# A change to a kernel

A Trainium2 kernel in raw Bass. Each change is traced through the code before it is run; then its result is given, and at the end why.

## The inputs

From the reference program:

~~~python
kernel_name = 'mk_adaln_d2_jaxref_r8_ebb0d4'
~~~

The reference program's inputs, by name, type and shape:

~~~text
L0_attn_x: float32 [4, 1024, 128]
L0_attn_context: float32 [2, 256, 128]
L0_attn_Wqkvu: float32 [512, 128]
L0_attn_bqkvu: float32 [512]
L0_attn_Wout: float32 [128, 128]
L0_attn_bout: float32 [128]
L0_attn_theta: float32 [16, 1, 8]
L0_attn_ln_w: float32 [128]
L0_attn_ln_b: float32 [128]
L0_ffn_Wg: float32 [128, 8]
L0_ffn_bg: float32 [8]
L0_ffn_W1: float32 [8, 128, 512]
L0_ffn_W2: float32 [8, 128, 512]
L0_ffn_W3: float32 [8, 512, 128]
L0_c: float32 [4, 128]
L0_wmod: float32 [128, 768]
L1_attn_Wq: float32 [128, 1024]
L1_attn_bq: float32 [1024]
L1_attn_Wk: float32 [128, 1024]
L1_attn_bk: float32 [1024]
L1_attn_Wv: float32 [128, 1024]
L1_attn_bv: float32 [1024]
L1_attn_Wo: float32 [1024, 128]
L1_attn_bo: float32 [128]
L1_ffn_router_w: float32 [128, 16]
L1_ffn_wg_r: float32 [16, 128, 32]
L1_ffn_wu_r: float32 [16, 128, 32]
L1_ffn_wd_r: float32 [16, 32, 128]
L1_ffn_wg_s: float32 [2, 128, 64]
L1_ffn_wu_s: float32 [2, 128, 64]
L1_ffn_wd_s: float32 [2, 64, 128]
L1_c: float32 [4, 128]
L1_wmod: float32 [128, 768]
~~~

## The kernel

This version passes the check below. Parts that the changes do not touch are left out, as marked.

~~~python
from contextlib import ExitStack
import numpy as np
import concourse.bass as bass
from concourse import mybir
from concourse.alu_op_type import AluOpType as ALU
ACT = mybir.ActivationFunctionType
F32 = mybir.dt.float32
F32R = mybir.dt.float32r
I32 = mybir.dt.int32
AX = mybir.AxisListType
P = 128
B, T, D = 4, 1024, 128
TB = T // P
NT = B * TB
G4 = 4
NGRP = NT // G4
# ... lines 17 to 20 left out
NSLOT = E0 * CAP
# ... lines 22 to 25 left out
NH, DH = 16, 64
HD = NH * DH
PH = NH // 4
E1, MR = 16, 32
NS, MS = 2, 64
MB = E1 * MR // P
# ... lines 32 to 38 left out
def rows(ap, count):
    p, w = ap.shape
    return ap.unsqueeze(1).to_broadcast([p, count, w])
class Steps:
    def __init__(self, sem):
        self.sem, self.n = sem, 0
    def did(self, ins):
        ins.then_inc(self.sem, 1)
        self.n += 1
        return self.n
# ... lines 49 to 55 left out
class Kernel:
    def __init__(self, nc, ctx, io):
        self.nc, self.ctx, self.io = nc, ctx, io
        self.mem, self.outer = ctx, []
        self.S = Semaphores(nc, ctx)
        self.pe, self.act, self.dve, self.pool, self.sp = nc.tensor, nc.scalar, nc.vector, nc.gpsimd, nc.sync
        self.psum = ctx.enter_context(nc.psum_tensor("psum", [P, 8, 512], F32))
        self.bank = [self.psum[:, i, :] for i in range(8)]
        self.vs = Steps(self.S["vector_step"])
        self.phases = 0
    def sb(self, name, shape, dt=F32):
        return self.mem.enter_context(self.nc.sbuf_tensor(f"sb_{name}", shape, dt))
# ... lines 68 to 79 left out
    def buffers(self):
        nc, io, sb = self.nc, self.io, self.sb
# ... lines 82 to 84 left out
        self.rowsb = sb("rows", [P, io["rows"].shape[1]])
# ... lines 86 to 91 left out
        self.h3T = sb("m_h3t", [P, NT * P])
# ... lines 93 to 95 left out
        for table, tile in ((CONSTS, self.consts), (COLS, self.cols), (ROWS, self.rowsb)):
            at = 0
# ... lines 98 to 101 left out
        self.chosen = nc.dram_tensor("chosen", [2 * NT * P, D], F32).ap()
    def stat_buffers(self, tag, n):
        sb = self.sb
# ... lines 105 to 107 left out
        sb = self.sb
# ... lines 109 to 111 left out
        self.LG = sb("lg", [P, NT, E0])
# ... lines 113 to 131 left out
        self.xn = sb("xn", [P, G4, D])
# ... lines 133 to 148 left out
    def l0_sync(self):
        sp, S, io = self.sp, self.S, self.io
# ... lines 151 to 166 left out
        part = NSLOT // 4
# ... lines 168 to 175 left out
        g, S = self.pool, self.S
# ... lines 177 to 191 left out
    def mod_tensor(self, lay):
        pe, S, bank, w = self.pe, self.S, self.bank, self.wmod[lay]
# ... lines 194 to 205 left out
        for b in range(B):
            first, second = bank[1 + 2 * (b % 2)], bank[(2, 0)[b % 2]]
# ... lines 208 to 214 left out
    def rotation_tensor(self):
        pe, S = self.pe, self.S
        pe.wait_ge(S["dma_consts"], 16)
        for k in range(2):
            pe.wait_ge(S["tok"], k + 1)
            for half in range(2):
                bk = self.bank[5 + half]
# ... lines 222 to 227 left out
        pe, S, bank = self.pe, self.S, self.bank
# ... lines 229 to 234 left out
        pe, S, bank = self.pe, self.S, self.bank
        pe.wait_ge(S["l0_hT"], g + 1)
        for j, bk in ((0, bank[3]), (1, bank[0])):
# ... lines 238 to 249 left out
        pe, S, bank = self.pe, self.S, self.bank
# ... lines 251 to 258 left out
        pe, S, bank = self.pe, self.S, self.bank
# ... lines 260 to 268 left out
        pe, S, bank = self.pe, self.S, self.bank
# ... lines 270 to 275 left out
        pe, S, bank = self.pe, self.S, self.bank
# ... lines 277 to 283 left out
        pe, S, bank = self.pe, self.S, self.bank
# ... lines 285 to 290 left out
        pe, S, bank = self.pe, self.S, self.bank
# ... lines 292 to 296 left out
    def route_tensor(self, b, g):
        pe, S, bank = self.pe, self.S, self.bank
# ... lines 299 to 301 left out
        at, w = 2 * D, TB * E0
# ... lines 303 to 306 left out
        pe, S = self.pe, self.S
# ... lines 308 to 340 left out
    def mod_scalar(self, lay):
        act, S, bank, mT, mB = self.act, self.S, self.bank, self.mT[lay], self.mB[lay]
        act.wait_ge(S["mod_T"], lay + 1)
        act.copy(mT[:], bank[0][:, 0:6 * B].rearrange("p (j b) -> p j b", j=6)).then_inc(S["mod_evT"], 1)
        for b in range(B):
            first, second = bank[1 + 2 * (b % 2)], bank[(2, 0)[b % 2]]
# ... lines 347 to 350 left out
        act, S = self.act, self.S
# ... lines 352 to 360 left out
        act, S = self.act, self.S
# ... lines 362 to 370 left out
        act, S, b = self.act, self.S, g // 2
# ... lines 372 to 376 left out
        act, S = self.act, self.S
# ... lines 378 to 381 left out
        act, S = self.act, self.S
# ... lines 383 to 388 left out
        act, S = self.act, self.S
# ... lines 390 to 397 left out
        act, S = self.act, self.S
# ... lines 399 to 403 left out
        act, S = self.act, self.S
# ... lines 405 to 413 left out
        act, S = self.act, self.S
# ... lines 415 to 418 left out
    def l0_scalar(self):
        act, S, io = self.act, self.S, self.io
# ... lines 421 to 452 left out
        v, vs = self.dve, self.vs
# ... lines 454 to 466 left out
    def stats(self, tiles, buf, at):
        v, vs = self.dve, self.vs
        st, mv, y, _, _, nm = buf
# ... lines 470 to 477 left out
    def mod_vector_first(self, lay):
        v, S = self.dve, self.S
        v.wait_ge(S["sc"], 1)
        v.wait_ge(S["mod_B"], lay * B)
        v.tensor_copy(self.scB[:], self.sc[:, lay, :].unsqueeze(2).to_broadcast([P, B, P])).then_inc(S["mod_scB"], 1)
    def mod_vector(self, lay):
        v, S, vs, mT, mB = self.dve, self.S, self.vs, self.mT[lay], self.mB[lay]
# ... lines 485 to 501 left out
        v, S, vs, th, cnt, r = self.dve, self.S, self.vs, self.th, self.cnt, self.tokT[1]
# ... lines 503 to 511 left out
        for part, src in ((C1, th), (C2, r), (C3, r)):
# ... lines 513 to 524 left out
    def l0_stats(self, b):
        v, S = self.dve, self.S
        v.wait_ge(S[f"dma_x{b}"], 16)
        at = slice(b * TB, (b + 1) * TB)
        self.stats([self.X[:, n, :] for n in range(b * TB, (b + 1) * TB)], self.stA, at).then_inc(S["ln1"], 1)
    def keys_biased(self, g):
        v, S = self.dve, self.S
        for j, bk in ((0, self.bank[3]), (1, self.bank[0])):
# ... lines 533 to 535 left out
            v.tensor_tensor(self.kv[:, 2 * j:2 * j + 2, :], bk.rearrange("p (a b) -> p a b", a=2),
                            rows(self.c["bkv"], 2), ALU.add).then_inc(S["l0_kvadd"], 1)
    def keys_rotated(self, g):
        v, S, half = self.dve, self.S, g % 2
# ... lines 540 to 545 left out
        v, S, b = self.dve, self.S, g // 2
# ... lines 547 to 554 left out
    def state_closed(self, b):
        v, S = self.dve, self.S
        v.wait_ge(S["l0_kva"], 2 * b + 2)
        v.wait_ge(S["l0_omm"], 2 * b)
        v.tensor_tensor(self.KVm[:], self.KVa[:], rows(self.c["headmask"], 2), ALU.mult).then_inc(S["l0_kvm"], 1)
    def out_weights(self, b):
        v, S, g = self.dve, self.S, self.gate[0, 2][:, b, :]
# ... lines 562 to 569 left out
        v, S, half = self.dve, self.S, g % 2
# ... lines 571 to 579 left out
        v, S = self.dve, self.S
# ... lines 581 to 585 left out
        v, S = self.dve, self.S
# ... lines 587 to 589 left out
    def output_added(self, g):
        v, S, bank = self.dve, self.S, self.bank
# ... lines 592 to 595 left out
        v.tensor_tensor(xs, xs, rows(self.gbo[:], G4), ALU.add).then_inc(S["l0_x"], 1)
    def input_stats(self, g):
        v, S = self.dve, self.S
        v.wait_ge(S["l0_x"], g + 1)
        v.wait_ge(S["l0_hn"], g)
        self.stats([self.X[:, g * G4 + i, :] for i in range(G4)], self.stC, slice(0, G4)).then_inc(S["ln3"], 1)
    def input_modulated(self, g):
        v, S, vs, b = self.dve, self.S, self.vs, g // 2
# ... lines 604 to 606 left out
        v.tensor_tensor(self.hm[:], self.hm[:], rows(self.mB[0][:, b, 3, :], G4), ALU.add).then_inc(S["l0_h2"], 1)
    def input_gated(self, g):
        v, S, bank = self.dve, self.S, self.bank
        v.wait_ge(S["l0_lgmm"], g + 1)
        v.tensor_tensor(self.LG[:, g * G4:(g + 1) * G4, :], bank[4][:, 0:G4 * E0].rearrange("p (a b) -> p a b", a=G4),
                        rows(self.c["bg"], G4), ALU.add).then_inc(S["l0_lg"], 1)
    def top2(self, buf, lg, oh, n, e, iota, top, first=None):
        v, vs = self.dve, self.vs
# ... lines 615 to 637 left out
        v, S = self.dve, self.S
# ... lines 639 to 644 left out
    def route_slots(self, b):
        v, S, vs = self.dve, self.S, self.vs
        bt = slice(b * TB, (b + 1) * TB)
        oh, seq, wk, pre, sf, sv, cum = self.oh, self.seq, self.rwk, self.pre, self.sf, self.sv, self.cum
        at, w = 2 * D, TB * E0
# ... lines 650 to 691 left out
        v, S, vs = self.dve, self.S, self.vs
# ... lines 693 to 744 left out
        sb = self.sb
# ... lines 746 to 756 left out
    def experts_sync(self):
        sp, S, io = self.sp, self.S, self.io
        def load_weights(e):
            i = e % 2
            sp.dma_start(self.w12[:, i, 0, :], io["w1"][e]).then_inc(S[f"dma_e_w{i}"], 16)
            sp.dma_start(self.w12[:, i, 1, :], io["w2"][e]).then_inc(S[f"dma_e_w{i}"], 16)
# ... lines 763 to 773 left out
        sp.dma_start(self.raw_kv[:], io["wkv1"]).then_inc(S["dma_wkv1"], 16)
        sp.dma_start(self.raw_gu[:], io["wgu"]).then_inc(S["dma_wgu"], 16)
        sp.dma_start(self.raw_q[:].rearrange("p h d -> p (h d)"), io["wq1"]).then_inc(S["dma_wq1"], 16)
        self.load_wo(0)
        self.load_wo(1)
        sp.dma_start(self.csQ[:].rearrange("p k t -> p (k t)"), io["csq"].to_broadcast([P, 2 * T])
# ... lines 780 to 786 stand in the diff
        for e in range(E0):
# ... lines 788 to 796 left out
    def experts_gpsimd(self):
        g, S = self.pool, self.S
        g.wait_ge(S["dma_zeroed"], 2 * B * 16)
        for e in range(E0):
            g.wait_ge(S["e_row"], e + 1)
            g.wait_ge(S["e_y"], e + 1)
            for a in range(ST):
                g.indirect_dma_start(out=self.chosen, out_offset=bass.IndirectOffsetOnAxis(
                    ap=self.row[:, e % 2, a:a + 1], axis=0), in_=self.ey[:, e % 2, a, :], in_offset=None,
                    bounds_check=2 * NT * P - 1, oob_is_err=False).then_inc(S[f"dma_e_y{e % 2}"], 16)
    def slots_tensor(self, e):
        pe, S, bank, i = self.pe, self.S, self.bank, e % 2
        pe.wait_ge(S[f"dma_e_x{i}"], 16 * (e // 2 + 1))
        pe.wait_ge(S["e_xT"], e)
        for a in range(ST):
            bk, col = (6, a) if a < 4 else (7, 0)
            ins = pe.transpose(bank[bk][:, col * P:(col + 1) * P], self.xe[:, i, a, 0:D], self.c["ident"])
        ins.then_inc(S["e_tr"], 1)
    def experts_tensor(self):
        pe, S, bank = self.pe, self.S, self.bank
        three = ((0, 0), (0, 1), (1, 0))
        self.slots_tensor(0)
        for e in range(E0):
# ... lines 820 to 837 left out
            for a in range(ST):
                bk, col = (4, a) if a < 4 else (5, 0)
# ... lines 840 to 843 left out
    def weights_scalar(self, e, m):
        act, S, i = self.act, self.S, e % 2
# ... lines 846 to 849 left out
        act.copy(self.ews[:, i, 0, :, cols], self.w12[:, i, :, cols]).then_inc(S["e_wh"], 1)
    def weights_vector(self, e, m):
        v, S, i = self.dve, self.S, e % 2
# ... lines 853 to 856 left out
    def experts_scalar(self):
        act, S, bank = self.act, self.S, self.bank
# ... lines 859 to 863 left out
        for e in range(E0):
            for m in range(NB):
# ... lines 866 to 873 left out
                if e and m % 2 == 0:
                    for name, hi, raw, _ in split[:1]:
                        act.wait_ge(S[f"dma_{name}"], 16)
                        act.copy(hi, raw).then_inc(S["w_high"], 1)
# ... lines 878 to 895 left out
        v, S, vs, i = self.dve, self.S, self.vs, e % 2
# ... lines 897 to 911 left out
        v, S, vs, bank = self.dve, self.S, self.vs, self.bank
# ... lines 913 to 942 left out
    def l1_weights(self):
        sb = self.sb
        self.Wkv = [sb(f"wkv{k}", [P, 2, HD], F32R) for k in range(2)]
# ... lines 946 to 952 stand in the diff
    def l1_buffers(self):
        sb = self.sb
# ... lines 955 to 963 stand in the diff
        self.Kb = twice("kb", [P, 2 * PH, DH])
# ... lines 965 to 973 stand in the diff
        self.xn1 = sb("a_xn", [P, G4, D])
        self.st1, self.st3 = (self.stat_buffers(f"s{x}", G4) for x in "13")
    def l1_sync(self):
        sp, S, io = self.sp, self.S, self.io
        rows_of = self.chosen.rearrange("(k n p) d -> p k n d", k=2, p=P)
        for i in range(2):
# ... lines 980 to 992 stand in the diff
    def keys_tensor(self, i, kv):
        pe, S, n, h = self.pe, self.S, i // 2, i % 2
        hs, at = self.hs1[(n // G4) % 2], (n % G4) * P
# ... lines 996 to 1001 left out
        for k, (part, ws) in enumerate(((0, 0), (1, 0), (0, 1))):
            ins = pe.matmul(self.bank[0], hs[:, part, at:at + P], self.Wkv[ws][:, h, w], start=(k == 0), stop=(k == 2))
        ins.then_inc(S["c_V" if kv else "c_K"], 1)
    def keys_turned1(self, i, xadd, h1, h3, lg):
# ... lines 1006 to 1011 stand in the diff
                               self.Kb[i % 2][:, 2 * j:2 * j + 2, :].rearrange("p h d -> p (h d)"), self.c["ident"])
        ins.then_inc(S["c_KT"], 1)
    def bank1_read(self, xadd, h1, h3, lg):
        pe, S = self.pe, self.S
        pe.wait_ge(S["c_x"], xadd)
# ... lines 1017 to 1027 stand in the diff
        ins.then_inc(S["c_Q"], 1)
# ... lines 1029 to 1121 stand in the diff
                            start=True, stop=True)
        ins.then_inc(S["c_lgmm"], 1)
    def l1_tensor(self):
        pe, S = self.pe, self.S
        steps = 2 * NT
# ... lines 1127 to 1134 stand in the diff
        for i in range(-2, steps + 1):
            if known(i + 2):
                self.keys_tensor(i + 2, 0)
# ... lines 1138 to 1169 stand in the diff
        act.wait_ge(S["c_S"], max(0, i - 1))
        act.activation(self.KT[i % 2][:].rearrange("p j t -> p (j t)"), self.bank[1], ACT.Relu
                       ).then_inc(S["c_KTc"], 1)
    def queries_scalar(self, m, j, bk):
# ... lines 1174 to 1201 stand in the diff
        act.wait_ge(S["c_ln" + sem], m + 1)
        act.wait_ge(S["c_xT1"], turned1)
# ... lines 1204 to 1209 left out
        act, S, b = self.act, self.S, m // 2
# ... lines 1211 to 1219 left out
        act, S, b = self.act, self.S, m // 2
# ... lines 1221 to 1223 left out
    def l1_scalar(self):
        S = self.S
        steps = 2 * NT
        known = lambda i: 0 <= i < steps
# ... lines 1228 to 1231 left out
        self.tiles_normed(1, self.xn1, self.st1, "1", 1, 0)
        for i in range(-2, steps + 1):
# ... lines 1234 to 1244 stand in the diff
                self.tiles_normed(i // 8 + 2, self.xn1, self.st1, "1", i // 8 + 2, max(0, i // 8 - 1))
            if known(i) and i % 8 == 6 and i >= 8:
                self.tiles_normed(i // 8 - 1, self.xn1, self.st3, "3", min(NGRP, i // 8 + 3), i // 8 - 1)
            if known(i) and i % 8 == 7 and i >= 8:
                self.tiles_scaled3(i // 8 - 1)
# ... lines 1250 to 1256 stand in the diff
            eng.tensor_tensor(G[:, k, :, :], G[:, k, :, :], self.w0[k][:, at].unsqueeze(2).to_broadcast([P, G4, D]),
                              ALU.mult).then_inc(S["c_mix"], 1)
        eng.wait_ge(S["c_mix"], 4 * m + 2)
        eng.tensor_tensor(G[:, 0, :, :], G[:, 0, :, :], G[:, 1, :, :], ALU.add).then_inc(S["c_mix"], 1)
# ... lines 1261 to 1264 left out
        eng.tensor_tensor(self.X[:, at, :], self.X[:, at, :], G[:, 0, :, :], ALU.add).then_inc(S["c_mixed"], 1)
    def stats_parts(self, m, stats, sem, ready):
        v, S, vs = self.dve, self.S, self.vs
        st, mv, y, h, t, nm = stats
# ... lines 1269 to 1297 left out
        S, hs = self.S, self.hs1[m % 2]
        eng.wait_ge(S["c_h1"], m + 1)
        eng.tensor_tensor(hs[:, 1, :], self.hT1[:], hs[:, 0, :].bitcast(F32), ALU.subtract).then_inc(S["c_hl"], 1)
    def keys_vector(self, i):
# ... lines 1302 to 1308 stand in the diff
        v, S, h = self.dve, self.S, i % 2
        v.wait_ge(S["c_V"], i + 1)
# ... lines 1311 to 1313 left out
                        ).then_inc(S["c_Va"], 1)
    def scores_vector(self, i):
# ... lines 1316 to 1347 stand in the diff
        v.wait_ge(S["c_Y"], n + 1)
        v.wait_ge(S["c_xb"], n // G4 + 1)
        v.tensor_tensor(x, self.bank[1][:, 0:D], x, ALU.add).then_inc(S["c_x"], 1)
    def logits_vector(self, m):
        v, S = self.dve, self.S
        v.wait_ge(S["c_lgmm"], m + 1)
        v.tensor_copy(self.lg1[:, m * G4:(m + 1) * G4, :].rearrange("p n e -> p (n e)"), self.bank[1][:, 0:G4 * E1]
                      ).then_inc(S["c_lg"], 1)
    def l1_vector(self):
        v, S, vs = self.dve, self.S, self.vs
        steps = 2 * NT
        known = lambda i: 0 <= i < steps
# ... lines 1360 to 1368 left out
        for i in range(-2, steps + 1):
            if i >= 0 and i % 8 == 2 and i // 8 + 2 < NGRP:
                parts = self.stats_parts(i // 8 + 2, self.st1, "1", ("c_mixed", i // 8 + 3))
            if i >= 8 and i % 8 == 4:
                some(parts, 30)
                parts = self.stats_parts(i // 8 - 1, self.st3, "3", ("c_x", 4 * (i // 8)))
            if i % 8 == 0 and i >= 16:
# ... lines 1376 to 1383 stand in the diff
            if known(i + 2):
# ... lines 1385 to 1412 stand in the diff
        g.wait_ge(S["c_xn1"], m + 1)
        g.tensor_tensor(self.X[:, at, :], self.X[:, at, :], rows(self.gbo1[:, b, :], G4), ALU.add
                        ).then_inc(S["c_xb"], 1)
    def gate_out(self, b):
        g, S = self.pool, self.S
# ... lines 1418 to 1420 left out
    def l1_gpsimd(self):
        g, S = self.pool, self.S
        steps = 2 * NT
# ... lines 1424 to 1430 stand in the diff
        self.gate_out(1)
# ... lines 1432 to 1434 left out
        for i in range(-2, steps):
# ... lines 1436 to 1443 left out
            if i in (25, 41):
# ... lines 1445 to 1450 stand in the diff
        self.hs3 = each("hs", [P, 2, G4 * P], F32R)
        self.hd3 = each("hd", [P, MB + 1, G4 * P])
# ... lines 1453 to 1462 left out
        pe, S, bank, hs, k = self.pe, self.S, self.bank, self.hs3[gi % 2], j % 2
# ... lines 1464 to 1472 left out
        pe, S = self.pe, self.S
# ... lines 1474 to 1478 left out
    def comb_tensor(self, q):
        pe, S = self.pe, self.S
        bk = self.bank[6 + q % 2]
# ... lines 1482 to 1488 left out
    def down_tensor(self, gi):
        pe, S, bank, hd = self.pe, self.S, self.bank, self.hd3[gi % 2]
        pe.wait_ge(S["m_hc"], MB * (gi + 1))
        pe.wait_ge(S["m_h"], (MB + 1) * (gi + 1))
        pe.wait_ge(S["m_y"], gi)
        pe.wait_ge(S["m_ct"], NGRP)
        for t in range(G4):
            for blk in range(MB + 1):
                ins = pe.matmul(bank[6][:, t * P:(t + 1) * P], hd[:, blk, t * P:(t + 1) * P], self.Wd[:, blk, :],
                                start=(blk == 0), stop=(blk == MB))
# ... lines 1499 to 1505 stand in the diff
        for blk in range(MB):
# ... lines 1507 to 1518 left out
        act, S, k = self.act, self.S, j % 2
# ... lines 1520 to 1523 left out
    def split_scalar(self, gi):
        act, S = self.act, self.S
        act.wait_ge(S["m_up"], (MB + 1) * max(0, gi - 1))
        act.copy(self.hs3[gi % 2][:, 0, :], self.h3T[:, gi * G4 * P:(gi + 1) * G4 * P]).then_inc(S["m_hh"], 1)
    def comb_scalar(self, q):
        act, S = self.act, self.S
# ... lines 1530 to 1533 left out
        act, S = self.act, self.S
# ... lines 1535 to 1549 left out
        v, S, k = self.dve, self.S, j % 2
# ... lines 1551 to 1556 left out
    def weight_vector(self, gi, blk, k):
        v, S, hd = self.dve, self.S, self.hd3[gi % 2][:, blk, :]
        v.wait_ge(S["m_h"], gi * (MB + 1) + blk + 2)
        v.wait_ge(S["m_ce"], gi * MB + blk + 1)
        v.tensor_tensor(hd, self.bank[4 + k], hd, ALU.mult).then_inc(S["m_hc"], 1)
    def split_vector(self, gi):
        v, S, hs = self.dve, self.S, self.hs3[gi % 2]
# ... lines 1564 to 1566 left out
    def down_vector(self, gi):
        v, S, vs = self.dve, self.S, self.vs
# ... lines 1569 to 1571 left out
        v.tensor_tensor(self.yo[:], self.bank[6].rearrange("p (n d) -> p n d", d=D),
                        rows(self.gate[1, 5][:, b, :], G4), ALU.mult).then_inc(S["m_y"], 1)
        v.wait_ge(S["m_y"], gi + 1)
        x = self.X[:, n0:n0 + G4, :]
# ... lines 1576 to 1583 stand in the diff
        k = vs.did(v.tensor_tensor(self.dl1[:], self.lg1[:], self.top1[0][:].unsqueeze(2).to_broadcast([P, NT, E1]),
                                   ALU.subtract))
# ... lines 1586 to 1591 stand in the diff
        k = vs.did(v.scalar_tensor_tensor(z[:], z[:], 1e-9, w2[:], ALU.mult, ALU.add))
# ... lines 1593 to 1608 left out
    def moe_vector(self):
# ... lines 1610 to 1625 left out
                    self.split_vector(gi + 1)
# ... lines 1627 to 1632 stand in the diff
            sp.dma_start(out[:, gi * G4:(gi + 1) * G4, :], self.X[:, gi * G4:(gi + 1) * G4, :]
# ... lines 1634 to 1672 left out
def build(nc, io):
# ... lines 1674 to 1680 stand in the diff
def layout(i):
    f = {k: np.asarray(a) for k, a in i.items()}
# ... lines 1683 to 1685 left out
    consts = np.concatenate([
        j[:, None] + P * np.arange(NT)[None, :], np.eye(P), (j[:, None] // 8 == j[None, :] // 8), (j[:, None] <= j[None, :]), np.ones((P, P)),
# ... lines 1688 to 1694 stand in the diff
    cols = np.concatenate([
        f["L0_c"].T, f["L1_c"].T, bqkvu[0:D, None], bqkvu[3 * D:, None], f["L0_attn_ln_w"][:, None],
# ... lines 1697 to 1700 left out
    return {
        "x": f["L0_attn_x"], "cols": cols, "consts": consts, "rows": rws,
        "wmod0": f["L0_wmod"], "wmod1": f["L1_wmod"], "w0": f["L0_attn_Wqkvu"].T, "wo0": f["L0_attn_Wout"].T,
        "csq": np.concatenate([cs, sn])[None, :].astype(np.float32),
# ... lines 1705 to 1711 stand in the diff
        "wd": np.concatenate([f["L1_ffn_wd_r"].reshape(E1 * MR, D), f["L1_ffn_wd_s"].reshape(NS * MS, D)]),
# ... lines 1713 to 1716 left out
def kernel(**inputs):
# ... lines 1718 to 1720 left out
    arrays, io = {}, {}
    for name, a in layout(inputs).items():
        arrays[f"in_{name}"] = np.ascontiguousarray(a)
        io[name] = nc.dram_tensor(f"in_{name}", a.shape, mybir.dt.from_np(a.dtype), kind="ExternalInput").ap()
    io["out"] = nc.dram_tensor("out", (B, T, D), F32, kind="ExternalOutput").ap()
# ... lines 1726 to 1728 left out
~~~

## The check

Each version is built for the chip and then run in the instruction-level simulator with its race detector on. The run must end, and the outputs must be finite and agree with the reference within bounds. A version can fail by a data race, a semaphore race, a deadlock, NaN or inf, wrong values, a read of memory that it has not written, or a refusal by the build. The simulator fills memory that was never written with NaN and refuses most reads of bytes that still belong to an earlier tile.

## Change 1, to the kernel above

~~~diff
--- before.py
+++ after.py
@@ -780,7 +780,6 @@
                      ).then_inc(S["dma_l1"], 16)
         sp.dma_start(self.Wr[:], io["wr"]).then_inc(S["dma_l1"], 16)
         sp.dma_start(self.Wd[:], io["wd"].rearrange("(m p) d -> p m d", p=P)).then_inc(S["dma_l1"], 16)
-        sp.dma_start(self.ex_in[:], io["expand"]).then_inc(S["dma_l1"], 16)
         sp.wait_ge(S["dma_dispatched"], 2 * NT * 16)
         load_slots(0)
         load_slots(1)
@@ -946,7 +945,6 @@
         self.Wgus = [sb(f"wgus{k}", [P, 2, (MB + 1) * P], F32R) for k in range(2)]
         self.Wd = sb("m_wd", [P, MB + 1, D])
         self.Wr = sb("m_wr", [P, E1])
-        self.ex_in = sb("m_ex0", [2 * E1, MB * P])
         self.Wq = [sb(f"a_wq{k}", [P, 2, HD // 2], F32R) for k in range(2)]
         self.Wog = [sb(f"a_wo{k}", [P, HD // P, D]) for k in range(2)]
         self.csQ = sb("a_csq", [P, 2, T])
@@ -955,9 +953,11 @@
         self.lg1 = sb("m_lg", [P, NT, E1])
         self.phase()
         twice = lambda name, shape, dt=F32, count=2: [sb(f"a_{name}{i}", shape, dt) for i in range(count)]
-        self.G = twice("g", [P, 2, G4, D])
+        self.G = sb("a_g", [P, 2, G4, D])
+        self.G1 = self.h3T[:, 2048:2048 + 2 * G4 * D].rearrange("p (k a d) -> p k a d", k=2, d=D)
         self.gbo1 = self.rowsb[:, 0:B * D].rearrange("p (b d) -> p b d", b=B)
-        self.state = sb("a_state", [P, NH // 2, 2, DH + 1])
+        self.state = twice("state", [P, PH, 2, DH + 1], F32, 3)
+        self.mid = sb("a_mid", [P, PH, 2, DH + 1])
         room = self.H2[:].rearrange("p n d -> p (n d)")[:, 0:NH // 2 * G4 * P]
         self.Qp = [sb("a_qp", [P, NH // 2, G4 * P])[:], room.rearrange("p (j t) -> p j t", j=NH // 2)]
         self.Qr = twice("qr", [P, 2, PH, P])
@@ -965,9 +965,9 @@
         self.Kr = twice("kr", [P, 2, 2 * PH, DH])
         self.Va = twice("va", [P, 2 * PH, DH + 1], F32, 3)
         self.KT = twice("kt", [P, PH, P])
-        self.Sm = sb("a_sm", [P, 2, PH, P])
+        self.Sm = sb("a_sm", [P, 2, PH, DH])
         self.den = sb("a_den", [P, 2, PH])
-        self.O = sb("a_o", [P, 2 * PH, DH])
+        self.O = sb("a_o", [P, 2, PH, DH])
         self.oT1 = sb("a_ot", [P, HD // P, P])
         self.hT1 = sb("a_ht", [P, G4 * P])
         self.hs1 = twice("hs", [P, 2, G4 * P], F32R)
@@ -980,13 +980,15 @@
             sp.wait_ge(S[f"dma_e_y{i}"], 16 * ST * E0 // 2)
         for m in range(NGRP):
             if m >= 2:
-                sp.wait_ge(S["c_mixed"], m - 1)
+                sp.wait_ge(S["c_mixed"], 1 if m == 2 else m)
             for k in range(2):
-                sp.dma_start(self.G[m % 2][:, k, :, :], rows_of[:, k, m * G4:(m + 1) * G4, :]
+                sp.dma_start(self.rows_of(m)[:, k, :, :], rows_of[:, k, m * G4:(m + 1) * G4, :]
                              ).then_inc(S[f"dma_g{m % 2}"], 16)
             if m in (4, 6):
                 sp.wait_ge(S["c_Y"], TB * (m // 2 - 1))
                 self.load_wo(m // 2)
+    def rows_of(self, m):
+        return self.G1 if m == 1 else self.G[:]
     def load_wo(self, b):
         self.sp.dma_start(self.Wog[b % 2][:], self.io["wo1"].rearrange("(m p) d -> p m d", p=P)
                           ).then_inc(self.S[f"dma_wo1_{b % 2}"], 16)
@@ -1006,6 +1008,7 @@
         pe, S = self.pe, self.S
         pe.wait_ge(S["c_Kb"], i + 1)
         pe.wait_ge(S["c_KTc"], i)
+        pe.wait_ge(S["c_state"], max(0, 2 * i - 1))
         self.bank1_read(xadd, h1, h3, lg)
         for j in range(PH):
             ins = pe.transpose(self.bank[1][:, j * P:(j + 1) * P],
@@ -1017,11 +1020,11 @@
         pe.wait_ge(S["c_h1"], h1)
         pe.wait_ge(S["c_h3"], h3)
         pe.wait_ge(S["c_lg"], lg)
-    def queries_block(self, m, j, bk, queries, states):
+    def queries_block(self, m, j, bk, queries, scores):
         pe, S, hs = self.pe, self.S, self.hs1[m % 2]
         pe.wait_ge(S["c_hl"], m + 1)
         pe.wait_ge(S["c_Qp"], queries)
-        pe.wait_ge(S["c_state"], states)
+        pe.wait_ge(S["c_Sm"], scores)
         for k, (ws, part) in enumerate(((0, 0), (0, 1), (1, 0))):
             ins = pe.matmul(self.bank[bk], self.Wq[ws][:, j // PH, (j % PH) * P:(j % PH + 1) * P], hs[:, part, :], start=(k == 0),
                             stop=(k == 2))
@@ -1029,93 +1032,104 @@
     def outputs_turned(self, i):
         pe, S = self.pe, self.S
         pe.wait_ge(S["c_On"], i + 1)
-        pe.wait_ge(S["c_state"], self.updates(i + 1))
-        pe.wait_ge(S["c_OTc"], i)
-        if i == 0:
-            pe.wait_ge(S["c_Qp"], 8)
-        for j in range(PH):
-            ins = pe.transpose(self.bank[6][:, j * P:(j + 1) * P],
-                               self.O[:, 2 * j:2 * j + 2, :].rearrange("p h d -> p (h d)"), self.c["ident"])
+        pe.wait_ge(S["c_Sm"], i + 1)
+        for q in range(2):
+            for x in range(2):
+                at = (2 * q + x) * P
+                ins = pe.transpose(self.bank[3][:, at:at + P],
+                                   self.O[:, q, 2 * x:2 * x + 2, :].rearrange("p j d -> p (j d)"), self.c["ident"])
         ins.then_inc(S["c_OT"], 1)
     def scores_tensor(self, i):
         pe, S, h, at = self.pe, self.S, i % 2, (i // 2) % G4 * P
         KT, Qp = self.KT[i % 2], self.Qp[(i // 8) % 2]
         pe.wait_ge(S["c_KTc"], i + 1)
-        pe.wait_ge(S["c_Qp"], 8 * (i // 8) + 4 * (h + 1))
-        pe.wait_ge(S["c_Sm"], i)
+        pe.wait_ge(S["c_Qp"], max(8 * (i // 8) + 4 * (h + 1), min(8 * NGRP, i + 9)))
+        pe.wait_ge(S["c_OTc"], i)
         for j in range(PH):
-            for r in range(2):
-                for q in range(2):
-                    p = slice(q * DH, (q + 1) * DH)
-                    ins = pe.matmul(self.bank[2 + q][r * DH:(r + 1) * DH, j * P:(j + 1) * P],
-                                    KT[p, j, r * DH:(r + 1) * DH], Qp[p, PH * h + j, at:at + P],
-                                    start=True, stop=True)
+            for q in range(2):
+                for r in range(2):
+                    p, t = slice(q * DH, (q + 1) * DH), slice(r * DH, (r + 1) * DH)
+                    ins = pe.matmul(self.bank[2 + q][t, j * DH:(j + 1) * DH], KT[p, j, t],
+                                    Qp[p, PH * h + j, at + r * DH:at + (r + 1) * DH], start=True, stop=True)
         ins.then_inc(S["c_S"], 1)
     def inter_tensor(self, i):
-        pe, S, h = self.pe, self.S, i % 2
-        Qr = self.Qr[i % 2]
+        pe, S, first = self.pe, self.S, (i // 2) % TB == 0
+        Qr, states = self.Qr[i % 2], (self.state[i % 3], self.mid)
         pe.wait_ge(S["c_On"], i)
-        if (i // 2) % TB == 0:
-            return
-        pe.wait_ge(S["c_Qr"], self.inters(i + 1))
-        pe.wait_ge(S["c_state"], self.updates(i - 1))
+        pe.wait_ge(S["c_Qr"], i + 1)
+        pe.wait_ge(S["c_state"], 2 * i + 2)
         for j in range(PH):
             for k in range(2):
-                for r in range(2):
+                for r in range(1 if first else 0, 2):
                     for q in range(2):
-                        p = slice(q * DH, (q + 1) * DH)
-                        ins = pe.matmul(self.bank[4 + q][r * DH:(r + 1) * DH, j * 65:(j + 1) * 65],
-                                        Qr[p, k, j, r * DH:(r + 1) * DH], self.state[p, PH * h + j, k, :],
+                        p, c = slice(q * DH, (q + 1) * DH), r ^ q
+                        ins = pe.matmul(self.bank[4 + q][c * DH:(c + 1) * DH, j * 65:(j + 1) * 65],
+                                        Qr[p, k, j, r * DH:(r + 1) * DH], states[r][p, j, k, :],
                                         start=(j == 0 and k == 0), stop=False, skip_group_check=True)
         ins.then_inc(S["c_inter"], 1)
-    def update_tensor(self, i):
-        pe, S = self.pe, self.S
+    def update_tensor(self, i, xadd, h1, h3, lg):
+        pe, S, last = self.pe, self.S, (i // 2) % TB == TB - 1
         Kr, Va = self.Kr[i % 2], self.Va[i % 3]
         pe.wait_ge(S["c_Va"], i + 1)
-        if (i // 2) % TB == TB - 1:
-            return
-        pe.wait_ge(S["c_Kr"], self.updates(i + 1))
-        pe.wait_ge(S["c_OTc"], i)
-        pe.wait_ge(S["c_Qp"], min(8 * NGRP, i + 9))
-        for j in range(PH):
+        pe.wait_ge(S["c_Kr"], i + 1)
+        pe.wait_ge(S["c_state"], 2 * i)
+        pe.wait_ge(S["c_KTc"], min(2 * NT, i + 1))
+        self.bank1_read(xadd, h1, h3, lg)
+        if i == 0:
+            pe.wait_ge(S["c_Qp"], 8)
+        for s in range(PH):
             for k in range(2):
-                for q in range(2):
-                    at = (j % 2) * 130 + k * 65
-                    ins = pe.matmul(self.bank[6 + j // 2][q * DH:(q + 1) * DH, at:at + 65], Kr[:, k, 2 * j + q, :],
-                                    Va[:, 2 * j + q, :], start=True, stop=True)
+                for r in range(2):
+                    if last and r == 1:
+                        continue
+                    j, t = (s + 3 * r) % PH, slice(r * DH, (r + 1) * DH)
+                    bk, at = (6 + r, j * 130 + k * 65) if j < 3 else (1, r * 130 + k * 65)
+                    if not last and (j, r, k) == (3, 0, 0):
+                        pe.wait_ge(S["c_U4"], i + 1 - 2 * (i // (2 * TB)))
+                    for q in range(2):
+                        ins = pe.matmul(self.bank[bk][q * DH:(q + 1) * DH, at:at + 65], Kr[t, k, 2 * j + q, :],
+                                        Va[t, 2 * j + q, :], start=True, stop=True)
+                    if (j, r, k) == (3, 1, 1):
+                        ins.then_inc(S["c_U4"], 1)
         ins.then_inc(S["c_U"], 1)
     def intra_tensor(self, i):
         pe, S, first = self.pe, self.S, (i // 2) % TB == 0
         Va = self.Va[i % 3]
         pe.wait_ge(S["c_Sm"], i + 1)
+        pe.wait_ge(S["c_inter"], i + 1)
         for j in range(PH):
             for q in range(2):
                 for r in range(2):
-                    ins = pe.matmul(self.bank[4 + q][r * DH:(r + 1) * DH, j * 65:(j + 1) * 65],
-                                    self.Sm[:, q, j, r * DH:(r + 1) * DH], Va[:, 2 * j + q, :],
-                                    start=(first and j == 0), stop=True, skip_group_check=True)
+                    t, c = slice(r * DH, (r + 1) * DH), r ^ q
+                    ins = pe.matmul(self.bank[4 + q][c * DH:(c + 1) * DH, j * 65:(j + 1) * 65], self.Sm[t, q, j, :],
+                                    Va[t, 2 * j + q, :], start=(first and r == 0 and j == 0), stop=True,
+                                    skip_group_check=True)
         ins.then_inc(S["c_I"], 1)
     def output1_tensor(self, n, h1, h3, lg):
         pe, S, b = self.pe, self.S, n // TB
         pe.wait_ge(S["c_OTc"], 2 * n + 2)
         pe.wait_ge(S["c_KTc"], min(2 * NT, 2 * n + 4))
+        pe.wait_ge(S["c_state"], min(4 * NT, 4 * n + 5))
         pe.wait_ge(S["c_Wog"], b + 1)
         self.bank1_read(n, h1, h3, lg)
         for m in range(HD // P):
             ins = pe.matmul(self.bank[1][:, 0:D], self.oT1[:, m, :], self.Wog[b % 2][:, m, :], start=(m == 0),
                             stop=(m == HD // P - 1))
         ins.then_inc(S["c_Y"], 1)
-    def tiles_turned(self, xn, sem, m, KT, xadd, h1, h3, lg):
+    def tiles_turned(self, xn, sem, m, KT, states, xadd, h1, h3, lg):
         pe, S = self.pe, self.S
         pe.wait_ge(S[sem], m + 1)
         pe.wait_ge(S["c_KTc"], KT)
+        pe.wait_ge(S["c_state"], states)
         self.bank1_read(xadd, h1, h3, lg)
         for t in range(G4):
             ins = pe.transpose(self.bank[1][:, t * P:(t + 1) * P], xn[:, t, :], self.c["ident"])
         ins.then_inc(S["c_xT" + sem[-1]], 1)
-    def logits_tensor(self, m):
+    def logits_tensor(self, m, xadd, states):
         pe, S = self.pe, self.S
         pe.wait_ge(S["c_h3"], m + 1)
+        pe.wait_ge(S["c_x"], xadd)
+        pe.wait_ge(S["c_state"], states)
         for t in range(G4):
             n = m * G4 + t
             ins = pe.matmul(self.bank[1][:, t * E1:(t + 1) * E1], self.h3T[:, n * P:(n + 1) * P], self.Wr[:],
@@ -1127,8 +1141,8 @@
         known = lambda i: 0 <= i < steps
         xadd = h1 = h3 = lg = 0
         pe.wait_ge(S["c_setup"], 3)
-        pe.wait_ge(S["dma_l1"], 4 * 16)
-        self.tiles_turned(self.xn1, "c_xn1", 0, 0, 0, 0, 0, 0)
+        pe.wait_ge(S["dma_l1"], 3 * 16)
+        self.tiles_turned(self.xn1, "c_xn1", 0, 0, 0, 0, 0, 0, 0)
         h1 += 1
         for j in range(8):
             self.queries_block(0, j, 6 + j % 2, max(0, j - 1), 0)
@@ -1138,32 +1152,34 @@
             if known(i + 1):
                 self.keys_turned1(i + 1, xadd, h1, h3, lg)
             if 0 <= i and i // 8 + 1 < NGRP:
-                self.queries_block(i // 8 + 1, i % 8, 7, i + 8, self.updates(i))
+                self.queries_block(i // 8 + 1, i % 8, 2, i + 8, i)
             if known(i - 1):
                 self.outputs_turned(i - 1)
             if known(i + 2):
                 self.keys_tensor(i + 2, 1)
             if i == -1 or (known(i) and i % 8 == 5 and i // 8 + 2 < NGRP):
                 m = i // 8 + 2
-                self.tiles_turned(self.xn1, "c_xn1", m, min(steps, i + 2), xadd, h1, h3, lg)
+                self.tiles_turned(self.xn1, "c_xn1", m, min(steps, i + 2), max(0, 2 * i + 1), xadd, h1, h3, lg)
                 h1 += 1
             if known(i) and i % 8 == 7 and i >= 8:
                 m = i // 8 - 1
-                self.tiles_turned(self.xn1, "c_xn3", m, min(steps, i + 2), xadd, h1, h3, lg)
+                self.tiles_turned(self.xn1, "c_xn3", m, min(steps, i + 2), max(0, 2 * i + 1), xadd, h1, h3, lg)
                 h3 += 1
-            if known(i):
-                self.scores_tensor(i)
-                self.inter_tensor(i)
-                self.update_tensor(i)
-                self.intra_tensor(i)
             if i >= 2 and i % 2 == 0:
                 self.output1_tensor((i - 2) // 2, h1, h3, lg)
                 xadd += 1
             if known(i) and i % 8 == 7 and i >= 8:
-                self.logits_tensor(i // 8 - 1)
+                self.logits_tensor(i // 8 - 1, xadd, 2 * i + 1)
                 lg += 1
-        self.tiles_turned(self.xn1, "c_xn3", NGRP - 1, steps, xadd, h1, h3, lg)
-        self.logits_tensor(NGRP - 1)
+            if known(i):
+                self.scores_tensor(i)
+                self.inter_tensor(i)
+            if known(i + 1):
+                self.update_tensor(i + 1, xadd, h1, h3, lg)
+            if known(i):
+                self.intra_tensor(i)
+        self.tiles_turned(self.xn1, "c_xn3", NGRP - 1, steps, 2 * steps, xadd, h1, h3, lg)
+        self.logits_tensor(NGRP - 1, xadd, 2 * steps)
     def keys_scalar(self, i):
         act, S = self.act, self.S
         act.wait_ge(S["c_KT"], i + 1)
@@ -1174,28 +1190,25 @@
         act, S = self.act, self.S
         act.wait_ge(S["c_Q"], 8 * m + j + 1)
         act.wait_ge(S["c_S"], max(0, 8 * (m - 1)))
-        act.wait_ge(S["c_Qr"], self.inters(8 * (m - 1)))
+        act.wait_ge(S["c_Qr"], max(0, 8 * (m - 1)))
         act.activation(self.Qp[m % 2][:, j, :], self.bank[bk], ACT.Relu, bias=self.c["bq1"][:, j:j + 1]
                        ).then_inc(S["c_Qp"], 1)
     def outputs_scalar(self, i):
         act, S, h = self.act, self.S, i % 2
         act.wait_ge(S["c_OT"], i + 1)
         act.wait_ge(S["c_Y"], i // 2)
-        act.copy(self.oT1[:, PH * h:PH * (h + 1), :].rearrange("p j t -> p (j t)"), self.bank[6]
-                 ).then_inc(S["c_OTc"], 1)
+        out, got = self.oT1[:, PH * h:PH * (h + 1), :], self.bank[3].rearrange("p (m t) -> p m t", t=P)
+        act.copy(out[:, 0:2, :], got[:, 0:2, :])
+        act.copy(out[:, 2:4, 0:DH], got[:, 2:4, DH:P])
+        act.copy(out[:, 2:4, DH:P], got[:, 2:4, 0:DH]).then_inc(S["c_OTc"], 1)
     def keys_rotated1(self, i):
         act, S, n = self.act, self.S, i // 2
-        if n % TB == TB - 1:
-            return
         act.wait_ge(S["c_Kb"], i + 1)
-        act.wait_ge(S["c_U"], self.updates(i - 1))
+        act.wait_ge(S["c_U"], max(0, i - 1))
         for k in range(2):
             ins = act.activation(self.Kr[i % 2][:, k, :, :], self.Kb[i % 2][:], ACT.Relu,
                                  scale=self.c[("cos1", "sin1")[k]][:, n:n + 1])
         ins.then_inc(S["c_Kr"], 1)
-    def updates(self, i):
-        i = max(0, i)
-        return i - sum(1 for x in range(i) if (x // 2) % TB == TB - 1)
     def tiles_normed(self, m, xn, stats, sem, turned1, turned3):
         act, S = self.act, self.S
         _, _, y, _, _, nm = stats
@@ -1234,11 +1247,11 @@
             if known(i + 1):
                 self.keys_scalar(i + 1)
             if 0 <= i and i // 8 + 1 < NGRP:
-                self.queries_scalar(i // 8 + 1, i % 8, 7)
+                self.queries_scalar(i // 8 + 1, i % 8, 2)
             if known(i - 1):
                 self.outputs_scalar(i - 1)
-            if known(i + 1):
-                self.keys_rotated1(i + 1)
+            if known(i + 2):
+                self.keys_rotated1(i + 2)
             if i == -1 or (known(i) and i % 8 == 5 and i // 8 + 2 < NGRP):
                 self.tiles_scaled1(i // 8 + 2)
             if known(i) and i % 8 == 4 and i // 8 + 2 < NGRP:
@@ -1250,7 +1263,7 @@
         self.tiles_normed(NGRP - 1, self.xn1, self.st3, "3", NGRP, NGRP - 1)
         self.tiles_scaled3(NGRP - 1)
     def mix(self, eng, m):
-        S, G, b = self.S, self.G[m % 2], m // 2
+        S, G, b = self.S, self.rows_of(m), m // 2
         at = slice(m * G4, (m + 1) * G4)
         eng.wait_ge(S[f"dma_g{m % 2}"], 32 * (m // 2 + 1))
         for k in range(2):
@@ -1302,7 +1315,7 @@
         v, S, h = self.dve, self.S, i % 2
         v.wait_ge(S["c_K"], i + 1)
         v.wait_ge(S["c_KT"], max(0, i - 1))
-        v.wait_ge(S["c_Kr"], self.updates(i - 1))
+        v.wait_ge(S["c_Kr"], max(0, i - 1))
         v.tensor_tensor(self.Kb[i % 2][:].rearrange("p h d -> p (h d)"), self.bank[0],
                         self.c["bk1"][:, h * 512:(h + 1) * 512], ALU.add).then_inc(S["c_Kb"], 1)
     def values_vector(self, i):
@@ -1316,32 +1329,41 @@
         v, S = self.dve, self.S
         v.wait_ge(S["c_S"], i + 1)
         v.wait_ge(S["c_I"], i)
-        v.tensor_tensor(self.Sm[:].rearrange("p q j t -> p (q j) t"),
-                        self.psum[:, 2:4, :].rearrange("p q (j t) -> p (q j) t", t=P),
-                        rows(self.c["cosmask"], 2 * PH), ALU.mult).then_inc(S["c_Sm"], 1)
+        v.tensor_tensor(self.Sm[:], self.psum[:, 2:4, 0:PH * DH].rearrange("p q (j t) -> p q j t", t=DH),
+                        self.c["cosmask"].unsqueeze(1).unsqueeze(1).to_broadcast([P, 2, PH, DH]), ALU.mult
+                        ).then_inc(S["c_Sm"], 1)
     def state_vector(self, i):
-        v, S, h, c = self.dve, self.S, i % 2, (i // 2) % TB
-        if c == TB - 1:
+        v, S, vs, c = self.dve, self.S, self.vs, (i // 2) % TB
+        three = lambda buf: buf[:, 0:3, :, :].rearrange("p j k d -> p (j k d)")
+        fourth = lambda buf: buf[:, 3, :, :].rearrange("p k d -> p (k d)")
+        state, mid, new = self.state[i % 3], self.mid, self.state[(i + 2) % 3]
+        last = c == TB - 1
+        v.wait_ge(S["c_U"], i + 1)
+        for part, u in ((fourth, self.bank[1][:, 0:130]), (three, self.bank[6][:, 0:390])):
+            if c == 0:
+                ins = v.tensor_copy(part(mid), u)
+            else:
+                ins = v.tensor_tensor(part(mid), u, part(state), ALU.add)
+            if last:
+                ins.then_inc(S["c_state"], 1)
+            else:
+                k = vs.did(ins)
+        if last:
             return
-        v.wait_ge(S["c_U"], self.updates(i + 1))
-        st = self.state[:, PH * h:PH * (h + 1), :, :].rearrange("p (x j) k d -> p x (j k d)", x=2)
-        u = self.psum[:, 6:8, 0:260]
-        if c == 0:
-            v.tensor_copy(st, u).then_inc(S["c_state"], 1)
-        else:
-            v.wait_ge(S["c_state"], self.updates(i))
-            v.tensor_tensor(st, u, st, ALU.add).then_inc(S["c_state"], 1)
+        v.wait_ge(vs.sem, k)
+        v.tensor_tensor(fourth(new), self.bank[1][:, 130:260], fourth(mid), ALU.add).then_inc(S["c_state"], 1)
+        v.tensor_tensor(three(new), self.bank[7][:, 0:390], three(mid), ALU.add).then_inc(S["c_state"], 1)
     def outputs_vector(self, i):
         v, S, vs = self.dve, self.S, self.vs
-        o = self.psum[:, 4:6, 0:260].rearrange("p q (j d) -> p q j d", d=65)
+        o = self.psum[:, 4:6, 0:260].rearrange("p r (x d) -> p r x d", d=65)
         v.wait_ge(S["c_I"], i + 1)
         k = vs.did(v.tensor_scalar(self.den[:], o[:, :, :, DH], 1e-6, None, ALU.max))
         v.wait_ge(vs.sem, k)
         k = vs.did(v.reciprocal(self.den[:], self.den[:]))
         v.wait_ge(vs.sem, k)
         v.wait_ge(S["c_OT"], i)
-        v.tensor_tensor(self.O[:].rearrange("p (j q) d -> p q j d", q=2), o[:, :, :, 0:DH],
-                        self.den[:].unsqueeze(3).to_broadcast([P, 2, PH, DH]), ALU.mult).then_inc(S["c_On"], 1)
+        v.tensor_tensor(self.O[:], o[:, :, :, 0:DH], self.den[:].unsqueeze(3).to_broadcast([P, 2, PH, DH]), ALU.mult
+                        ).then_inc(S["c_On"], 1)
     def output1_vector(self, n):
         v, S = self.dve, self.S
         x = self.X[:, n, :]
@@ -1376,8 +1398,6 @@
                 self.logits_vector(i // 8 - 2)
             if known(i - 1):
                 self.outputs_vector(i - 1)
-            if i >= 3 and i % 2 == 1:
-                self.output1_vector((i - 3) // 2)
             if known(i + 2):
                 self.keys_vector(i + 2)
             some(parts, 2)
@@ -1385,28 +1405,26 @@
                 self.values_vector(i + 2)
             if i == -1:
                 self.low_part(v, 1)
+            if i >= 2 and i % 2 == 0:
+                self.output1_vector((i - 2) // 2)
             if known(i):
                 self.scores_vector(i)
             some(parts, 2)
-            if known(i):
-                self.state_vector(i)
-        self.output1_vector(NT - 1)
+            if known(i + 1):
+                self.state_vector(i + 1)
         some(self.stats_parts(NGRP - 1, self.st3, "3", ("c_x", NT)), 30)
         self.logits_vector(NGRP - 1)
     def queries_gpsimd(self, i):
         g, S, h, n = self.pool, self.S, i % 2, i // 2
         c = n % TB
-        if c == 0:
-            return
+        t = slice(DH if c == 0 else 0, P)
         g.wait_ge(S["c_Qp"], 8 * (i // 8) + 4 * (h + 1))
-        g.wait_ge(S["c_inter"], self.inters(i - 1))
-        qp = self.Qp[(i // 8) % 2][:, PH * h:PH * (h + 1), (n % G4) * P:(n % G4 + 1) * P]
+        g.wait_ge(S["c_inter"], max(0, i - 1))
+        qp = self.Qp[(i // 8) % 2][:, PH * h:PH * (h + 1), (n % G4) * P + t.start:(n % G4 + 1) * P]
         for k in range(2):
-            ins = g.tensor_tensor(self.Qr[i % 2][:, k, :, :], qp, rows(self.csQ[:, k, c * P:(c + 1) * P], PH), ALU.mult)
+            ins = g.tensor_tensor(self.Qr[i % 2][:, k, :, t], qp, rows(self.csQ[:, k, c * P + t.start:(c + 1) * P], PH),
+                                  ALU.mult)
         ins.then_inc(S["c_Qr"], 1)
-    def inters(self, i):
-        i = max(0, i)
-        return i - sum(1 for x in range(i) if (x // 2) % TB == 0)
     def bias_added(self, m):
         g, S, b = self.pool, self.S, m // 2
         at = slice(m * G4, (m + 1) * G4)
@@ -1424,7 +1442,7 @@
         known = lambda i: 0 <= i < steps
         for va in self.Va:
             g.memset(va[:, :, DH], 1.0).then_inc(S["c_setup"], 1)
-        g.wait_ge(S["dma_l1"], 4 * 16)
+        g.wait_ge(S["dma_l1"], 3 * 16)
         g.wait_ge(S["dma_rows1"], 16)
         g.tensor_tensor(self.gbo1, rows(self.c["bo1"], B), self.gate[1, 2][:], ALU.mult).then_inc(S["c_setup"], 1)
         self.gate_out(0)
@@ -1445,6 +1463,7 @@
                 self.gate_out((i + 7) // 16)
     def moe_buffers(self):
         sb = self.sb
+        self.ex_in = sb("m_ex0", [2 * E1, MB * P])
         self.ex = sb("m_ex", [2 * E1, MB * P], F32R)
         each = lambda name, shape, dt=F32: [sb(f"m_{name}{i}", shape, dt) for i in range(2)]
         self.sg3 = each("sg", [P, G4 * P])
@@ -1499,7 +1518,7 @@
         ins.then_inc(S["m_down"], 1)
     def moe_tensor(self):
         pe, S = self.pe, self.S
-        pe.wait_ge(S["dma_l1"], 4 * 16)
+        pe.wait_ge(S["dma_l1"], 3 * 16)
         for j in range(MB + 1):
             self.gate_up_tensor(0, j)
         self.comb_tensor(0)
@@ -1576,8 +1595,6 @@
         v.tensor_tensor(x, x, self.yo[:], ALU.add).then_inc(S["m_x"], 1)
     def weights1_vector(self):
         v, S, vs = self.dve, self.S, self.vs
-        v.wait_ge(S["dma_l1"], 4 * 16)
-        v.tensor_copy(self.ex[:], self.ex_in[:])
         v.wait_ge(S["c_lg"], NGRP)
         self.top2(self.t1, self.lg1[:], [o[:] for o in self.oh1], NT, E1, self.c["iota16"],
                   [t[:] for t in self.top1])
@@ -1586,6 +1603,8 @@
         v.tensor_tensor(self.w2[:], self.top1[1][:], self.top1[0][:], ALU.subtract).then_inc(S["m_d2"], 1)
     def weights2_vector(self):
         v, S, vs, z, w1, w2, cm = self.dve, self.S, self.vs, self.z1, self.w1, self.w2, self.cm1
+        v.wait_ge(S["dma_l1"], 4 * 16)
+        v.tensor_copy(self.ex[:], self.ex_in[:])
         v.wait_ge(S["m_exp"], 1)
         k = vs.did(v.tensor_reduce(z[:], self.dl1[:], AX.X, ALU.add))
         v.wait_ge(vs.sem, k)
@@ -1627,6 +1646,7 @@
         self.down_vector(NGRP - 1)
     def moe_sync(self):
         sp, S = self.sp, self.S
+        sp.dma_start(self.ex_in[:], self.io["expand"]).then_inc(S["dma_l1"], 16)
         out = self.io["out"].rearrange("b (c p) d -> p (b c) d", p=P)
         for gi in range(NGRP):
             sp.wait_ge(S["m_x"], gi + 1)
@@ -1674,7 +1694,7 @@
     with ExitStack() as ctx:
         Kernel(nc, ctx, io).build()
 CONSTS = [("token", NT), ("ident", P), ("headmask", P), ("upto", P), ("ones", P), ("pos", TB), ("iota8", E0), ("iota16", E1),
-          ("cos1", NT), ("sin1", NT), ("cosmask", P), ("quarter", 1)]
+          ("cos1", NT), ("sin1", NT), ("cosmask", DH), ("quarter", 1)]
 COLS = [("cT", 2 * B), ("bq", 1), ("bu", 1), ("lnw", 1), ("lnb", 1), ("bq1", NH // 2)]
 EARLY_ROWS = 4
 ROWS = [("theta", D), ("bkv", 2 * D), ("bout", D), ("bg", E0), ("bk1", HD), ("bv1", HD), ("bo1", D)]
@@ -1688,7 +1708,7 @@
         j[:, None] + P * np.arange(TB)[None, :],
         np.broadcast_to(np.arange(E0)[None, :], (P, E0)), np.broadcast_to(np.arange(E1)[None, :], (P, E1)),
         np.tile(cs.reshape(TB, P).T, (1, B)), np.tile(sn.reshape(TB, P).T, (1, B)),
-        np.where(j[:, None] <= j[None, :], np.cos(np.pi / (2.0 * T) * (j[None, :] - j[:, None])), 0.0),
+        np.where(j[:, None] % DH <= j[None, 0:DH], np.cos(np.pi / (2.0 * T) * (j[None, 0:DH] - j[:, None] % DH)), 0.0),
         np.full((P, 1), np.pi / 2),
     ], axis=1).astype(np.float32)
     bqkvu = f["L0_attn_bqkvu"]
@@ -1705,7 +1725,7 @@
         "wq1": f["L1_attn_Wq"],
         "wkv1": np.concatenate([f["L1_attn_Wk"].reshape(D, 2, HD // 2), f["L1_attn_Wv"].reshape(D, 2, HD // 2)],
                                axis=2),
-        "wo1": f["L1_attn_Wo"],
+        "wo1": f["L1_attn_Wo"].reshape(2, 2, 2, 2, DH, D).transpose(0, 3, 1, 2, 4, 5).reshape(HD, D),
         "wgu": np.stack([np.concatenate([f[f"L1_ffn_w{k}_r"].transpose(1, 0, 2).reshape(D, E1 * MR),
                                          f[f"L1_ffn_w{k}_s"].transpose(1, 0, 2).reshape(D, NS * MS)], axis=1)
                          for k in "gu"], axis=1),
~~~

### Trace

1. The hunks in order.
   - `experts_sync`/`l1_weights`: the `ex_in` load and buffer leave. They reappear in `moe_buffers`/`moe_sync`, and the early waits on `dma_l1` drop from 64 to 48.
   - `l1_buffers`: one `G`, with `G1` in `h3T` columns 2048 to 3071. `state` becomes three buffers plus `mid`; `Sm` and `O` are reshaped.
   - `l1_sync`: `c_mixed` waits and `rows_of(m)`.
   - PE: bank 1 gains `c_state` waits. Queries go to bank 2 and turned outputs to bank 3. Scores are halved to 64 tokens; inter, update and intra are rewritten, with new semaphore `c_U4`. Update uses banks 6, 7 and 1. In the loop, output1 and logits move ahead of scores, and update runs one step ahead.
   - ACT: three copies out of bank 3; `keys_rotated1(i + 2)`; `updates` removed.
   - DVE: smaller mask multiply, two-stage state, `output1_vector` moved, `state_vector(i + 1)`.
   - GpSimd: half-width `Qr` at the first chunk; `inters` removed.
   - MoE and layout: the `ex` copy moves to `weights2_vector`; `cosmask` is 64 wide; `wo1` is permuted.

2. Is `ex` written before it is read? The load raises `dma_l1` from 48 to 64, and `v.wait_ge(S["dma_l1"], 4 * 16)` precedes the copy in `weights2_vector`. Waits for 48 cover exactly the three loads issued earlier. The reader of `ex` is in left-out lines.

3. Space. The L1 phase loses 4096 bytes per partition in `G`, 2048 in `Sm` and 2048 in `ex_in`. It gains 4 x 2080 - 4160 = 4160 in state. The total shrinks. The MoE phase gets back the 2048 that the permanent area lost.

4. `G` reuse. m = 2 waits `c_mixed` 1, the same value as before. m = 3 waits 3, so mixes 0 to 2 are done before the load. `G1` covers h3T groups 4 and 5 (512 columns each), first written by `tiles_scaled3(4)` at i = 47, long after mix 1. This closes.

5. Head order. Bank 4+q half `c = r ^ q` holds token half r, so for q = 1 the halves are swapped. `act.copy(out[:, 2:4, 0:DH], got[:, 2:4, DH:P])` and its twin swap them back. Turned block 2q+x holds heads 4x+2jj+q, and `transpose(0, 3, 1, 2, 4, 5)` gives (h, q, x, jj), which matches.

6. Row tiles sharing a bank.
   - Scores: row tile q writes only bank 2+q.
   - Intra: row tile r writes half r^q of bank 4+q, where inter used row tile q. The added `pe.wait_ge(S["c_inter"], i + 1)` separates them. Inside intra, the two row tiles of a bank use different quadrants, which the Trainium skill's PSUM page reports as clean.
   - Update: r = 1 reaches j = 3 at s = 0 and r = 0 reaches it at s = 3, both in bank 1. The wait on `c_U4` is 1 for i = 0. For i = 16 it is 17 - 2 = 15, against 14 earlier increments plus the current one. This closes.

7. Banks 2 and 3. `queries_block` at i waits `c_Sm` i, so scores i-1 have been read. `scores_tensor` waits `c_Qp` min(64, i+9) and `c_OTc` i, so both banks are drained. `outputs_turned(i-1)` waits `c_Sm` i. This closes.

8. State buffers. `c_state` rises by 2 per step: two on the last chunk's `mid` parts, two on `new` otherwise. `state_vector(i+1)` overwrites `mid` and `state[i % 3]`, both read by inter i. It waits `c_U` i+2, raised by update(i+1), which follows inter i on PE. The skill's tensor-engine page states that matmuls complete in program order. Its own earlier state write is covered too, since update(i) waited `c_state` 2i.

9. Can PE and DVE make progress in an early trip, i = 2?
   - DVE `outputs_vector(1)` raises `c_On` to 2, PE turns, and ACT copies (`c_OTc` 2).
   - `output1_tensor(0)` needs `c_state` 5, which is `fourth(new)` of step 2, reached during trip 1.
   - `output1_vector(0)` then raises `c_x` to 1 ahead of `scores_vector(2)`.
   - PE scores and inter follow, then `update_tensor(3, ...)` with `c_x` 1, so `state_vector(3)` is fed.
   This trip closes.

10. Bank 1 drains named by update. `update_tensor` calls `self.bank1_read(xadd, h1, h3, lg)`, which waits on four counts. `c_x`: closed in step 9. `c_h1`: at i = 5, ACT reaches `tiles_scaled1(2)` after `keys_rotated1(7)`, which needs `c_Kb` 8. DVE supplies that from `keys_vector(7)` before its state step, so this closes.

11. Is `c_lg` met in time? Take i = 15, the first trip with `i % 8 == 7 and i >= 8`.
    - PE runs `self.logits_tensor(i // 8 - 1, xadd, 2 * i + 1)` with m = 0, then `lg += 1` makes lg 1. Its own wait for `c_state` 31 is met by step 15's first increment, during trip 14.
    - PE runs scores 15 and inter 15, then `update_tensor(16, xadd, h1, h3, 1)`, whose `pe.wait_ge(S["c_lg"], lg)` needs `c_lg` 1.
    - The increment is in `logits_vector(0)`, which DVE calls under `if i % 8 == 0 and i >= 16`, at i = 16.
    - DVE in trip 15 ends with `self.state_vector(i + 1)`, that is step 16, and its first line is `v.wait_ge(S["c_U"], i + 1)`, a wait for 17.
    - `c_U` 17 is raised only at the end of update 16, which PE has not started.

12. Can anything break that ring? The DVE queue is in order, so trip 16 cannot start before `state_vector(16)` passes. PE likewise issues update 16 after its wait. The printed loop has no other `logits_vector` call until the one after the loop, which comes later still. `c_U` reached 16 from updates 0 to 15, one short. Under the old order update ran on its own trip and had no bank 1 drain. The first `c_lg` wait after the logits was then in the next trip's `keys_turned1`, and DVE's trip-15 state step needed only PE work issued before that wait.

13. Remaining places, briefly. `queries_gpsimd` writes columns 64 to 127 on the first chunk, and inter skips r = 0 there. Intra uses `start=(first and r == 0 and j == 0)`, which reaches the half inter left untouched. The mask multiply has three free dimensions, like the existing normalisation in `outputs_vector`. No earlier failure shows.

14. Forecast: trips up to 14 run cleanly as far as the printed lines show. At trip 15 PE waits for `c_lg` 1 before update 16, while DVE waits for update 16 before it can read the logits. The cycle depends on program order alone, so it arises on every schedule and the kernel should stop there.

Verdict before the run: it deadlocks (chance of passing: 4 in 100).

### Result

The version deadlocked.

~~~text
DeadlockException: Deadlock detected!
simulate(): machine quiescent with 49 timeline(s) still parked — deadlock:
  core 0 I-14367: parked on SemWait { wait: SyncWait { sync_type: semaphore, id: 220, ant_name: Some("c_KT"), wait_mode: sem_ge_imm, wait_value: Some(18), wait_reg: None }, receive_overhead_ns: 4 }
  core 0 I-15805: parked on SemWait { wait: SyncWait { sync_type: semaphore, id: 223, ant_name: Some("c_U"), wait_mode: sem_ge_imm, wait_value: Some(17), wait_reg: None }, receive_overhead_ns: 7 }
  core 0 I-17494: parked on SemWait { wait: SyncWait { sync_type: semaphore, id: 228, ant_name: Some("c_inter"), wait_mode: sem_ge_imm, wait_value: Some(17), wait_reg: None }, receive_overhead_ns: 35 }
[cut]
~~~

## Trying a fix

Steps 11 and 12 found it. The `c_U` 17 line is `state_vector(16)`; `c_KT` 18 and `c_inter` 17 fit waits behind stalled PE. The printed message is cut before any `c_lg` line. `logits_vector` must precede the state step in its own trip.

~~~diff
--- before.py
+++ after.py
@@ -1395,6 +1395,4 @@
                 some(parts, 30)
                 parts = self.stats_parts(i // 8 - 1, self.st3, "3", ("c_x", 4 * (i // 8)))
-            if i % 8 == 0 and i >= 16:
-                self.logits_vector(i // 8 - 2)
             if known(i - 1):
                 self.outputs_vector(i - 1)
@@ -1411,4 +1409,6 @@
                 self.scores_vector(i)
             some(parts, 2)
+            if known(i) and i % 8 == 7 and i >= 8:
+                self.logits_vector(i // 8 - 1)
             if known(i + 1):
                 self.state_vector(i + 1)
~~~

In trip 15 PE issues the logits before scores 15, so DVE can copy them after `scores_vector(15)` and raise `c_lg` before waiting for update 16. The calls still cover groups 0 to 6 in order, with group 7 after the loop. Every drain stays in place and no memory is added. The remaining risk is a fault in the head reordering, the later chunk boundaries or the MoE phase; the stopped run reached neither of the last two, nor the comparison with the reference. Chance of passing: 82 in 100.

The patched version passed the check.

The run confirms that with `logits_vector` ahead of the state step the check passes, and with it the head reordering, later chunks and MoE phase on this simulated run; the patched version was not run on a chip. The patch cures the fault. It keeps the whole change and gives up only the logits copy's later place on DVE. By the code, a place just before `scores_vector(i)` would also serve.

## Why change 1 failed

The rule that decides the case comes from the code: each queue passes its waits in program order, so an increment placed behind a wait cannot feed the work that this wait needs. Before the change, update had no bank 1 drain and ran in its own trip, so the late `logits_vector` call was safe.

A chip would hang too (not run); the Trainium skill's page on debugging hangs lists unsatisfiable semaphore waits as a cause.

The trace in hindsight. Steps 11 and 12 decided it, and they hold. The `c_U` wait of 17 in the message confirms the DVE side; PE's wait follows from the code, and the passing run, whose patch moves only the `logits_vector` call, bears it out. Step 6 overreaches, away from the cause: the clean runs on different quadrants that it cites are for two different engines, not for two row tiles of PE, and the same page quotes the vendor that different row tiles cannot access one bank at the same time. Step 10 named four counts and closed only two; `c_h3` is met because `logits_tensor(0)` already waited for 1, and `c_lg` was carried to step 11. Step 2 left the reader of `ex` to omitted lines. The patched version keeps the layouts and bank use of steps 4 to 8, and its run shows no second fault. That run does not settle whether the two row tiles inside `intra_tensor`, which share a bank with no wait between them, are safe on a chip.

To carry over. When work on one queue is moved earlier or gains a wait, as with the bank drain here, check for each count it waits on that the incrementing engine reaches that increment before its own wait on the moved work, especially in trips with occasional extra steps.
